# Collecting, merging and finishing the last lone batches within their own trip of the main loop, instead of one trip later

A Trainium2 kernel in Tile, reviewed for correctness before it was run.

## The reference

~~~python
import numpy as np
import jax
import jax.numpy as jnp
def _softmax(x, axis=-1):
    return jax.nn.softmax(x, axis=axis)
def _gelu(x):
    return jax.nn.gelu(x, approximate=True)
def _silu(x):
    return jax.nn.silu(x)
def _sigmoid(x):
    return jax.nn.sigmoid(x)
def _layernorm(x, axis=-1, eps=1e-05):
    m = jnp.mean(x, axis=axis, keepdims=True)
    v = jnp.var(x, axis=axis, keepdims=True)
    return (x - m) / jnp.sqrt(v + eps)
def _scatter_add(tgt, idx, src, axis=0):
    return tgt.at[idx].add(src)
def _segment_sum(src, seg, n):
    return jax.ops.segment_sum(src, seg, n)
kernel_name = 'mk_gnn_preln_d1_gnn_r8_49c34e'
def setup_inputs(seed: int=0):
    np.random.seed(seed)
    _w = jnp.asarray
    def _rec_inputs():
        import jax
        import jax.numpy as jnp
        _gk = jax.random.key(seed)
        x = -0.000202 + 1 * jax.random.normal(jax.random.fold_in(_gk, 1), (12500, 128), jnp.float32)
        _s = jax.random.randint(jax.random.fold_in(_gk, 2), (200000,), 0, 12500, jnp.int32)
        _d = jax.random.randint(jax.random.fold_in(_gk, 3), (200000,), 0, 12500, jnp.int32)
        _loop = jnp.arange(12500, dtype=jnp.int32)
        src = jnp.concatenate([_s, _d, _loop])
        dst = jnp.concatenate([_d, _s, _loop])
        _o = jnp.argsort(dst, stable=True)
        src = src[_o]
        dst = dst[_o]
        edge_attr_64 = 0.000155561 + 1.00019 * jax.random.normal(jax.random.fold_in(_gk, 11), (412500, 64), jnp.float32)
        return (x, src, dst, edge_attr_64)
    x, src, dst, edge_attr_64 = _rec_inputs()
    def _L0_gnn_setup():
        import jax, jax.numpy as jnp
        import numpy as np
        N_NODES, N_EDGES = (6250, 75000)
        NODE_DIM, EDGE_DIM = (128, 64)
        H, HD = (4, 32)
        key = jax.random.key(seed)
        k = jax.random.split(key, 6)
        node_features = jax.random.normal(k[0], (N_NODES, NODE_DIM), jnp.float32)
        edge_indices = jax.random.randint(k[1], (2, N_EDGES), 0, N_NODES, jnp.int32)
        edge_features = jax.random.normal(k[2], (N_EDGES, EDGE_DIM), jnp.float32)
        W_node = jax.random.normal(k[3], (H * HD, NODE_DIM), jnp.float32) / np.sqrt(NODE_DIM).astype(np.float32)
        W_edge = jax.random.normal(k[4], (H * HD, EDGE_DIM), jnp.float32) / np.sqrt(EDGE_DIM).astype(np.float32)
        a = jax.random.normal(k[5], (H, 3 * HD), jnp.float32)
        return {'node_features': node_features, 'edge_indices': edge_indices, 'edge_features': edge_features, 'W_node': W_node, 'W_edge': W_edge, 'a': a}
    _L0_gnn_all = _L0_gnn_setup()
    _L0_gnn_in = {k: v for k, v in _L0_gnn_all.items() if k in ('W_node', 'W_edge', 'a')}
    del _L0_gnn_all
    return {'x': x, 'src': src, 'dst': dst, 'edge_attr_64': edge_attr_64, 'L0_gnn_W_node': _L0_gnn_in['W_node'], 'L0_gnn_W_edge': _L0_gnn_in['W_edge'], 'L0_gnn_a': _L0_gnn_in['a']}
def reference(x, src, dst, edge_attr_64, L0_gnn_W_node, L0_gnn_W_edge, L0_gnn_a):
    import jax
    import jax.numpy as jnp
    def _L0_gnn_ref(node_features, edge_indices, edge_features, W_node, W_edge, a):
        import jax, jax.numpy as jnp
        import numpy as np
        N_NODES, N_EDGES = (6250, 75000)
        NODE_DIM, EDGE_DIM = (128, 64)
        H, HD = (4, 32)
        num_nodes = node_features.shape[0]
        num_edges = edge_indices.shape[1]
        h = (node_features @ W_node.T).reshape(num_nodes, H, HD)
        e = (edge_features @ W_edge.T).reshape(num_edges, H, HD)
        src, tgt = (edge_indices[0], edge_indices[1])
        h_src = h[src]
        h_tgt = h[tgt]
        att_in = jnp.concatenate([h_src, h_tgt, e], axis=-1)
        att = jnp.sum(att_in * a, axis=-1)
        att = jnp.where(att > 0, att, 0.2 * att)
        m = jnp.maximum(jax.ops.segment_max(att, tgt, num_segments=num_nodes), 0.0)
        ex = jnp.exp(att - m[tgt])
        ones = jnp.ones((num_edges,), node_features.dtype)
        deg = jax.ops.segment_sum(ones, tgt, num_segments=num_nodes)
        denom = jax.ops.segment_sum(ex, tgt, num_segments=num_nodes) + (num_edges - deg)[:, None] * jnp.exp(-m)
        w = ex / denom[tgt]
        h_prime = jax.ops.segment_sum(w[:, :, None] * h_src, tgt, num_segments=num_nodes)
        return h_prime.reshape(num_nodes, H * HD)
    edge_index = jnp.stack([src, dst])
    h = jnp.maximum(_layernorm(x, axis=-1), 0.0)
    x = x + _L0_gnn_ref(h, edge_index, edge_attr_64, L0_gnn_W_node, L0_gnn_W_edge, L0_gnn_a)
    return x
_drawn_inputs = setup_inputs
def setup_inputs(seed=0):
    import zlib
    import numpy as np
    out = dict(_drawn_inputs(seed))
    spreads = {}
    factors = {}
    for name, (base, spread) in spreads.items():
        noise = np.random.default_rng([zlib.crc32(name.encode()), seed]).standard_normal(out[name].shape)
        drawn = base * np.exp(spread * noise) if base else spread * noise
        out[name] = jnp.asarray(drawn.astype(out[name].dtype))
    for name, factor in factors.items():
        out[name] = (out[name] * factor).astype(out[name].dtype)
    return out
~~~

## The kernel before

This version passed the check below.

Parts that the change does not touch are left out, as marked.

~~~python
from contextlib import ExitStack
import concourse.bass as bass
import concourse.tile as tile
from concourse import mybir
from concourse.bass import ds
from concourse.masks import make_identity
from concourse._compat import with_exitstack
F32 = mybir.dt.float32
BF16 = mybir.dt.bfloat16
I32 = mybir.dt.int32
U8 = mybir.dt.uint8
AF = mybir.ActivationFunctionType
OP = mybir.AluOpType
AX = mybir.AxisListType
ENG = mybir.EngineType
P = 128
N = 12500
D = 128
E = 412500
K = 64
H = 4
HD = D // H
T = 7
CE = T * P
CT = 2 * T
NCH = -(-E // CE)
LAST = -(-(E - (NCH - 1) * CE) // P)
SB = 4
CB = 2 * SB - 1
NBT = -(-NCH // CB)
ALONE = 4
NSC = -(-(NCH + CB) // 2)
NC2 = NSC * 2
HALF = 4 * P
MB = 2
MC = MB * CB
W = 32
G = 4
RING = 3
AHEAD = 4
EARLY = 5
NB = -(-N // P)
NQ = NB * (P // W)
GB = 7
XB = 9
LOOSE = 4
RAW = (T * CB, XB)
XS = 3
R = 2 * SB * H
NQT = P // R
AW = HD + 3
HB = HD + 1
EROW = H * AW
ROW = EROW + H
SPLIT = 2 * AW
RUN = (G - 1) * ROW + SPLIT
BUF = max(CE, MC * 2 * AW, CB * H * AW)
BANKS = 2
BIG = 2.0**100
ROWSEMS = 8
WIDE = ROW * 4
NODE = H * 4
LEVELS = 5
RINGS = 8192
RL = 32
SPROWS = 96
ACTROWS = 64
EVERY = 4
EPS = 1e-5
def tiles_of(c):
    return 0 if c >= NCH else T if c < NCH - 1 else LAST
def rows_of(c, t):
    return min(P, E - c * CE - t * P)
def chunk_of(b):
    return min(b * CB, NCH)
def by_row(b):
    return (2 if b % EVERY == 0 else 1) if LOOSE < b < NBT - 1 else 0
def merges():
    pairs = [(b, b + MB - 1) for b in range(0, NBT - ALONE, MB)]
    return pairs + [(b, b) for b in range(len(pairs) * MB, NBT)]
def merge_of(b):
    return next((i, j) for i, j in merges() if i <= b <= j)
def chunks_of(first, last):
    return chunk_of(last + 1) - chunk_of(first)
def parts():
    got, b0 = [], 0
    for n in [GB] * (NB // GB - 1) + [GB // 2, GB - GB // 2]:
        last = (b0 + n) * P + 2 * W
        b = next((b for _, b in merges() if chunk_of(b + 1) * CE * N >= last * E), NBT - 1)
        got.append((b0, n, b if b0 + n < NB else NBT - 1))
        b0 += n
    return got
# ... lines 93 to 109 left out
):
    nc = tc.nc
    NG = -(-NC2 // P)
    const = ctx.enter_context(tc.tile_pool(name="const", bufs=1))
    dram = ctx.enter_context(tc.tile_pool(name="dram", bufs=1, space=bass.MemoryType.DRAM))
    padded = dram.tile([NB * P + 1, ROW], F32, name="table")
    table = padded[:NB * P, :]
    table_b = padded.bitcast(U8).rearrange("n c -> (n c)")
    near = dram.tile([NB * P, H], F32, name="near")
    near_b = near.bitcast(U8).rearrange("n c -> (n c)")
    pens = dram.tile([NC2, CE + 1], F32, name="pens")
    ident = const.tile([P, P], F32, name="ident")
    make_identity(nc, ident)
    rsame = const.tile([P, W], F32, name="rsame")
    tsel = const.tile([P, P // W], F32, name="tsel")
    riota = const.tile([P, W], F32, name="riota")
    nc.gpsimd.iota(riota, pattern=[[1, W]], base=0, channel_multiplier=0,
                   allow_small_or_imprecise_dtypes=True)
    eps = const.tile([P, 1], F32, name="eps")
    nc.gpsimd.memset(eps, EPS)
    rcol = const.tile([P, 1], F32, name="rcol")
    pid_c = const.tile([P, 1], I32, name="pid_c")
    nc.gpsimd.iota(pid_c, pattern=[[0, 1]], base=0, channel_multiplier=1)
    floor = const.tile([P, NC2], F32, name="floor")
    acc = const.tile([P, NQ, AW], F32, name="acc")
    lastm = const.tile([P, NC2, 2], F32, name="lastm")
    new = const.tile([P, NC2], F32, name="new")
    shared = const.tile([P, NC2], I32, name="shared")
    q0 = shared[0:1, :]
    row_at = shared[P // 2:P // 2 + NBT - 3, :2 * P]
    least_b = const.tile([1, NC2], I32, name="least_b")
    wa3 = const.tile([P, SB, R], F32, name="wa3")
    ext = const.tile([P, NG, 2], F32, name="ext")
    base = const.tile([1, NC2], F32, name="base")
    bad = const.tile([1, NC2], F32, name="bad")
    left_row = bad[:, :NSC]
    logits = const.tile([P, T, R], F32, name="logits")
    nc.gpsimd.memset(logits, 0.0)
    pen_sb = const.tile([R, CE + 1], F32, name="pen_sb")
    nc.gpsimd.memset(pen_sb, 0.0)
    total = const.tile([1, 1], I32, name="total")
    lw = const.tile([P, CB, W * H], F32, name="lw")
    power = const.tile([P, LEVELS], I32, name="power")
    for k in range(LEVELS):
        nc.vector.memset(power[:, k:k + 1], W >> (k + 1))
    gate = const.tile([P, 1], F32, name="gate")
    carry_m = const.tile([P, 1], F32, name="carry_m")
    nc.gpsimd.memset(carry_m, 0.0)
    carry = const.tile([P, AW - 1], F32, name="carry")
    nc.gpsimd.memset(carry, 0.0)
    near_sems = [tc.alloc_semaphore(f"near{k}") for k in range(2)]
    near_done = [0, 0]
    late_sems, late_done = [tc.alloc_semaphore("late")], [0]
    row_sems = [tc.alloc_semaphore(f"rows{k}") for k in range(ROWSEMS)]
    row_done = [0] * ROWSEMS
    lone_sems = [tc.alloc_semaphore(f"lone{k}") for k in range(ROWSEMS)]
    lone_done = [0] * ROWSEMS
    indices = ctx.enter_context(tc.tile_pool(name="indices", bufs=AHEAD))
    opening = ctx.enter_context(tc.tile_pool(name="ring0", bufs=1))
    second = ctx.enter_context(tc.tile_pool(name="ring1", bufs=1))
    def index(b):
        t = indices.tile([P, CB, 2, T], I32, name="ends")
        nc.sync.dma_start(t.rearrange("p q w t -> p (q w t)"), ends[:, chunk_of(b) * 2 * T:(chunk_of(b) + CB) * 2 * T])
        return t
    with (
        tc.manual_schedule(),
        tc.tile_pool(name="prep3", bufs=2) as p3,
        tc.tile_pool(name="prep1", bufs=1) as p1,
        tc.tile_pool(name="prep2", bufs=2) as p2,
        tc.tile_pool(name="prep_ps1", bufs=1, space=bass.MemoryType.PSUM) as pp1,
        tc.tile_pool(name="prep_ps", bufs=2, space=bass.MemoryType.PSUM) as pps,
    ):
        early = [index(b) for b in range(2)]
        raw = [opening.tile([P, T * CB, ROW], F32, name="hs"), second.tile([P, T * CB, ROW], F32, name="hs")]
# ... lines 184 to 189 left out
        wn = p1.tile([P, D], F32, name="wn")
        nc.scalar.dma_start(wn, w_node)
        we = p1.tile([P, 2, K], F32, name="we")
        for s in range(2):
            nc.scalar.dma_start(we[:, s, :], w_edge)
        ac = p1.tile([P, 3], F32, name="ac")
        nc.scalar.dma_start(ac, a_col)
        first = p1.tile([P, 1], F32, name="first")
        nc.scalar.activation(first, eps, AF.Sqrt)
        pid = p1.tile([P, 1], I32, name="pid")
        nc.vector.tensor_copy(pid, pid_c)
        pr = p1.tile([P, 2], I32, name="pr")
        nc.vector.tensor_scalar(pr[:, 0:1], pid, W - 1, None, op0=OP.bitwise_and)
        nc.vector.tensor_scalar(pr[:, 1:2], pid, 5, None, op0=OP.arith_shift_right)
        prf = p1.tile([P, 2], F32, name="prf")
# ... lines 205 to 210 left out
        wall = p1.tile([P, ROW], F32, name="wall")
        nc.vector.memset(wall, 0.0)
        tn = p1.tile([P, NB, H], F32, name="tn")
        loaded = []
        def load_extents():
            for g in range(NG):
                n = min(P, NC2 - g * P)
                dch = p3.tile([P, XB, D], F32, name="xg", bufs=5).rearrange("p b d -> p (b d)")[:, :CE].bitcast(I32)
                nc.sync.dma_start(dch[:n, :], dstc[g * P:g * P + n, :])
                loaded.append(dch)
        def lines():
            t = p3.tile([P, XB, D], F32, name="xg", bufs=5).rearrange("p b d -> p (b d)")
            return t[:, :NC2], t[:, NC2:2 * NC2]
        def extent(g):
            n = min(P, NC2 - g * P)
            dch = loaded[g]
            pen = p3.tile([P, XB, ROW], F32, name="rows").rearrange("p b d -> p (b d)")[:, :CE + 1]
            rise = p3.tile([P, XB, D], F32, name="xg", bufs=5).rearrange("p b d -> p (b d)")[:, :CE - 1].bitcast(I32)
# ... lines 229 to 238 left out
        def load_rows(b0, n):
# ... lines 240 to 246 left out
            else:
                full = min(n, (N - b0 * P) // P)
                s.x = p3.tile([P, XB, D], F32, name="xg", bufs=5)
# ... lines 250 to 255 left out
            s.stats = p2.tile([P, XB, 2, 3], F32, name="stats", bufs=5)
# ... lines 257 to 262 left out
        def measure(u):
            s = u.s
            for i in range(u.i0, u.i0 + u.m):
                nc.vector.bn_stats(s.stats[:, i, :, :].rearrange("p a b -> p (a b)"), s.x[:, i, :])
            if u is not s.units[-1]:
                return
            n = s.n
            tot = p2.tile([P, XB, 2], F32, name="tot", bufs=5)
            nc.vector.tensor_tensor(tot[:, :n, :], s.stats[:, :n, 0, 1:], s.stats[:, :n, 1, 1:], op=OP.add)
            dif = p2.tile([P, XB], F32, name="dif", bufs=5)
# ... lines 273 to 277 left out
        def root(s):
            n = s.n
            s.rstd = p2.tile([P, XB], F32, name="rstd", bufs=5)
            nc.scalar.activation(s.rstd[:, :n], s.var, AF.Sqrt, bias=eps, scale=1.0 / D)
            rooted.append(s)
        def deviate(s):
            n = s.n
            nc.vector.reciprocal(s.rstd[:, :n], s.rstd[:, :n])
            s.shift = p2.tile([P, XB], F32, name="shift", bufs=5)
            nc.vector.scalar_tensor_tensor(s.shift[:, :n], s.mean2, -0.5, s.rstd[:, :n], op0=OP.mult, op1=OP.mult)
        def normalize(u):
            s = u.s
            u.hn = p2.tile([P, XS, D], F32, name="hn", bufs=3)
            for i in range(u.m):
                k = slice(u.i0 + i, u.i0 + i + 1)
                if i == XS - 1 and u.i0 < 2 * XS:
                    nc.vector.tensor_scalar(u.hn[:, i, :], s.x[:, k, :].rearrange("p b d -> p (b d)"),
                                            s.rstd[:, k], s.shift[:, k], op0=OP.mult, op1=OP.add)
                else:
                    nc.scalar.activation(u.hn[:, i, :], s.x[:, k, :].rearrange("p b d -> p (b d)"), AF.Identity,
                                         scale=s.rstd[:, k], bias=s.shift[:, k])
        def turn(u):
            pt = pps.tile([P, XS, P], F32, name="pt")
# ... lines 301 to 303 left out
        def keep_turned(u):
            u.hT = p2.tile([P, XS, P], F32, name="hT", bufs=3)
            nc.vector.tensor_scalar(u.hT[:, :u.m, :], u.pt[:, :u.m, :], 0.0, None, op0=OP.max)
        def project(u):
            u.ph = pps.tile([P, XS, ROW], F32, name="ph")
            for i in range(u.m):
                nc.tensor.matmul(u.ph[:, i, :], u.hT[:, i, :], wall, start=True, stop=True)
        def keep_rows(u):
            s = u.s
            if u is s.units[0] and not s.raw:
                s.rows = p3.tile([P, XB, ROW], F32, name="rows")
            rows = s.rows[:, u.i0:u.i0 + u.m, :]
            nc.scalar.copy(rows, u.ph[:, :u.m, :])
            nc.vector.memset(rows[:, :, :EROW].rearrange("p b (h k) -> p b h k", h=H)[:, :, :, HD:HD + 2], 1.0)
            return s if u is s.units[-1] and not s.raw else None
        def write(s):
            nc.scalar.dma_start(table[s.b0 * P:(s.b0 + s.n) * P, :].rearrange("(b p) c -> p b c", p=P),
                                s.rows[:, :s.n, :])
            nc.vector.tensor_copy(tn[:, s.b0:s.b0 + s.n, :], s.rows[:, :s.n, EROW:])
        def keep_near():
            pn = pp1.tile([NB, H, P], F32, name="pn")
            for h in range(H):
                nc.tensor.transpose(pn[:, h, :], tn[:, :, h], ident)
            turned = p1.tile([NB, P, H], F32, name="turned")
# ... lines 328 to 349 left out
        a_diag = p1.tile([P, 3, H], F32, name="a_diag")
        nc.vector.tensor_tensor(a_diag, ac[:, :, None].to_broadcast([P, 3, H]),
                                tsel[:, None, :].to_broadcast([P, 3, H]), op=OP.mult)
        pw = pp1.tile([P, D], F32, name="pw")
# ... lines 354 to 356 left out
        pa = pp1.tile([P, 2 * H], F32, name="pw")
# ... lines 358 to 360 left out
        def edge_matrix():
            pe = pp1.tile([P, H], F32, name="pw")
# ... lines 363 to 367 left out
        def chunk_ranges():
# ... lines 369 to 373 left out
            pb = [pp1.tile([P, NC2], F32, name=f"pb{k}") for k in range(2)]
# ... lines 375 to 420 left out
        while k < len(units):
# ... lines 422 to 433 left out
            if k + 2 < len(units):
                turn(units[k + 2])
                u = units[k + 2]
                if u is u.s.units[-1]:
                    load_next()
            full = keep_rows(units[k]) if 0 <= k else None
            for _ in range(1 if k < whole - 4 else 3):
                if done < min(k + ahead + 1, len(units)) and (done < whole or k >= whole - 4):
                    measure(units[done])
                    done += 1
# ... lines 444 to 457 left out
    work = stack.enter_context(tc.tile_pool(name="work", bufs=1))
    rings = [opening, second, stack.enter_context(tc.tile_pool(name="ring2", bufs=1))]
    ps = stack.enter_context(tc.tile_pool(name="ps", bufs=1, space=bass.MemoryType.PSUM))
    bank = ps.tile([P, T * R + W + GB * 4 + MC * 2 + (LEVELS - 1) * T * CB], F32, name="exr")
# ... lines 462 to 466 left out
    z_ps = ps.tile([2 * R, CE], F32, name="z")
    nc.scalar.copy(rows_ps, riota)
    hot = work.tile([P, T, CB, W], F32, name="hot")
    away = work.tile([P, CB * T], I32, name="away")
    odd = work.tile([P, CB * T], I32, name="odd")
    pick = work.tile([P, T, CB, W * H // 2], F32, name="pick")
    class Batch:
        pass
    def load(s):
        c0 = s.c0
        s.eft = work.tile([P, SB, CE], F32, name="eft")
# ... lines 478 to 480 left out
    def load_near(s):
        _, at = nc.values_load_multi_w_load_instructions(
            least_b[0:1, s.c0:s.c0 + s.chunks], engines=[ENG.SP], min_val=0, max_val=(NB * P - W) * NODE,
            skip_runtime_bounds_check_because="a dst is at most N, and N + W at most NB * P")
        for i, v in enumerate(at):
            by_itself(nc.sync.dma_start(
# ... lines 487 to 493 left out
    def choose(s):
# ... lines 495 to 500 left out
        for k in range(LEVELS):
            n = W * H >> (k + 1)
            bit = (bits_ps[:, k, :] if k < LEVELS - 1 else odd).rearrange("p (q t) -> p t q", t=T)[:, :, :s.chunks]
            if k:
                more = pick[:, :, :s.chunks, n:2 * n]
            else:
                more = lw[:, None, :s.chunks, n:].to_broadcast([P, T, s.chunks, n])
            nc.vector.copy_predicated(pick[:, :, :s.chunks, :n], bit[:, :, :, None].to_broadcast([P, T, s.chunks, n]), more)
    def open_rows(s):
        s.hs = raw[s.b] if s.b < 2 else rings[s.b % RING].tile([P, T * CB, ROW], F32, name="hs")
        s.left = P * by_row(s.b)
    def clear_rows(s):
        s.tiles = []
        for t in range(T):
            for q in range(s.chunks):
                if t >= tiles_of(s.c0 + q) or rows_of(s.c0 + q, t) < P:
                    nc.vector.memset(s.hs[:, t * CB + q, :], 0.0)
                if t < tiles_of(s.c0 + q) and t * CB + q >= (RAW[s.b] if s.b < 2 else by_row(s.b)):
                    s.tiles.append((t, q))
    def gather(s, behind=None):
        if behind is not None:
            hold = nc.gpsimd.memset(gate, 0.0)
            tc.add_manual_dep(hold.ins, behind.ins.name,
                              mybir.DependencyInfo(mybir.DependencyClass.Sync, mybir.DependencyReason.DATA))
        for t, q in s.tiles:
            n = rows_of(s.c0 + q, t)
            load = nc.gpsimd.indirect_dma_start(
                out=s.hs[:n, t * CB + q, :], out_offset=None, in_=table[:, :],
                in_offset=bass.IndirectOffsetOnAxis(ap=s.ends[:n, q, 0, t:t + 1], axis=0))
            if s.b == NBT - 1 and t >= EARLY:
                by_itself(load, "late", late_sems, late_done, 0)
            else:
                by_itself(load, f"rows{s.b}", row_sems, row_done, s.b % ROWSEMS)
    def by_itself(load, group, sems, done, k):
# ... lines 535 to 538 left out
    def row_by_row(s, engine, kind, n):
# ... lines 540 to 542 left out
        while last > s.left:
            first = max(s.left, last - RL, (last - 1) // P * P)
            _, at = nc.values_load_multi_w_load_instructions(
                row_at[s.b - 2:s.b - 1, first:last], engines=[kind], min_val=0, max_val=(NB * P - 1) * WIDE,
                skip_runtime_bounds_check_because="a src is below N, and N at most NB * P")
            for i, v in enumerate(at, first):
                by_itself(engine.dma_start(s.hs[i % P:i % P + 1, i // P, :].bitcast(U8),
# ... lines 550 to 564 left out
    def on_half(s, step):
        tc.declare_no_dep(step.ins, group=f"z{s.b + 1}", reason="the next batch has the other 32 partitions")
        tc.add_manual_dep(step.ins, s.made.ins.name, mybir.DependencyInfo(mybir.DependencyClass.Sync, mybir.DependencyReason.DATA))
    def begin(s):
        s.z = z_ps[s.b % 2 * R:(s.b % 2 + 1) * R, :]
        for part in (slice(0, HALF), slice(HALF, CE)):
            for j in range(SB):
                n = P if 2 * j + 1 < CB else K
                s.made = own_half(s, nc.tensor.matmul(s.z[:, part], wa3[:n, j, :], s.eft[:n, j, part],
                                                      start=(j == 0), stop=(j == SB - 1)))
    def mark(s):
        s.hot = hot
        if s.b == NBT - 1:
            s.hot = work.tile([P, SB, CE], F32, name="eft").rearrange("p j e -> p (j e)")[
                :, :T * CB * W].rearrange("p (t q r) -> p t q r", q=CB, r=W)
        dk = work.tile([P, CB * T], I32, name="dk")
        dst = s.ends[:, :, 1, :]
        nc.vector.tensor_scalar(dk.rearrange("p (q t) -> p q t", t=T), dst, W - 1, None, op0=OP.bitwise_and)
        key = work.tile([P, CB * T], F32, name="key")
# ... lines 584 to 591 left out
    def weigh(s, before):
        if s.b:
            landed(nc.vector, f"rows{s.b}", row_sems, row_done, s.b % ROWSEMS,
                   s.hs[:, RAW[1] if s.b == 1 else by_row(s.b):EARLY * CB if s.b == NBT - 1 else T * CB, :],
                   *([s.ends[:, :, :, :]] if s.b < NBT - 1 else []))
        if by_row(s.b):
            landed(nc.vector, f"lone{s.b}", lone_sems, lone_done, s.b % ROWSEMS, s.hs[:, :by_row(s.b), :])
        zst = work.tile([P, T, R], F32, name="zst")
        att = work.tile([P, BUF], F32, name="a")[:R, :CE]
        up = ps.tile([P, BANKS * 512], F32, name="up")[:R, :CE]
        own = s.hs[:, :, :EROW].rearrange("p (t q) (h k) -> p t q h k", t=T, h=H)[:, :, :s.chunks, :, AW - 1]
        def grouped(what, g):
            return what.rearrange("r (t g i) -> r g t i", g=NQT, i=R)[:, g, :, :]
        for t0, t1 in ((0, EARLY), (EARLY, T)) if s.b == NBT - 1 else ((0, T),):
            if t0:
                landed(nc.vector, "late", late_sems, late_done, 0, s.hs[:, EARLY * CB:, :], s.ends[:, :, :, :])
# ... lines 608 to 616 left out
            on_half(s, nc.vector.scalar_tensor_tensor(z, att[:, e0:e1], 0.2, att[:, e0:e1], op0=OP.mult, op1=OP.max))
            if before:
                collect(before, 0)
            on_half(s, nc.vector.tensor_tensor_scan(up[:, e0:e1], s.pen[:, e0:e1], z, up[:, e0 - 1:e0] if e0 else 0.0,
                                                    op0=OP.add, op1=OP.max))
        m = work.tile([P, BUF], F32, name="m")[:R, :CE]
        nc.vector.tensor_tensor_scan(m[:, ::-1], s.pen[:, CE:0:-1], up[:, ::-1], 0.0, op0=OP.add, op1=OP.max)
        on_half(s, nc.vector.tensor_tensor(att, s.z, m, op=OP.subtract))
        both = work.tile([P, 2, T, R], F32, name="both")
        for g in range(NQT):
            nc.scalar.activation(both[g * R:(g + 1) * R, 0, :, :], grouped(att, g), AF.Exp)
        if before:
            collect(before, 1)
        for g in range(NQT):
            nc.vector.scalar_tensor_tensor(both[g * R:(g + 1) * R, 1, :, :], grouped(s.pen[:, 1:], g), -1.0 / BIG,
# ... lines 632 to 635 left out
    def scatter(s):
# ... lines 637 to 642 left out
        for g in range(2):
# ... lines 644 to 648 left out
            pa = ps.tile([P, RUN], F32, name="pa", bufs=3)
# ... lines 650 to 654 left out
    def scatter_few(s, by_chunk):
        for q in range(s.chunks):
# ... lines 657 to 659 left out
            if q % G == 0:
                pa = ps.tile([P, RUN], F32, name="pa", bufs=3)
# ... lines 662 to 668 left out
    def collect(s, g):
        pa = s.sums[g]
        step = G - 1 if s.chunks == CB else G
        first, last = merge_of(s.b)
        if s.b == first and g == 0:
            n = chunks_of(first, last)
            if s.b < NBT - 1:
                r = work.tile([P, AW * (MC + 1)], F32, name="r")
            else:
                r = pick.rearrange("p t q n -> p (t q n)")
            merged[first] = r[:, :AW * (n + 1)].rearrange("p (d c) -> p d c", d=AW)
        for q in range(g * step, min(g * step + G, s.chunks)):
            at = 1 + s.c0 - chunk_of(first) + q
            row = (q - g * step) * W
            for h in range(H):
                k = (q - g * (G - 1)) * ROW + h * AW - g * SPLIT
                if s.chunks < CB:
                    k = h * AW
                if k < 0 or k + AW > RUN:
                    continue
                to = merged[first][h * W:(h + 1) * W, :, at]
                nc.scalar.copy(to, pa[row:row + W, k:k + AW])
    def merge(c0, n, r):
        flat = (AW - 1) * (n + 1)
        f = ps.tile([P, BANKS * 512], F32, name="up")[:, :flat].rearrange("p (d c) -> p d c", d=AW - 1)
        nc.vector.memset(f[:, :, 0], 0.0)
        m = r[:, AW - 1, 1:n + 1]
        run = work.tile([P, MC + 1], F32, name="run")
        nc.vector.tensor_copy(run[:, 0:1], carry_m)
        mc = work.tile([P, MC], F32, name="mc")
# ... lines 699 to 702 left out
        dif = work.tile([P, 2, MC], F32, name="dif")
# ... lines 704 to 707 left out
        scale = work.tile([P, MC], F32, name="scale")
# ... lines 709 to 713 left out
        val = work.tile([P, CE], F32, name="up")[:, :flat].rearrange("p (d c) -> p d c", d=AW - 1)
# ... lines 715 to 718 left out
        put = work.tile([P, BUF], F32, name="a")[:, :MC * 2 * AW].rearrange("p (c j d) -> p c j d", c=MC, j=2)
# ... lines 720 to 734 left out
    def load_chunks(g):
        n = min(P, NC2 - g * P)
        dch = work.tile([P, CE], I32, name="up")
# ... lines 738 to 743 left out
    def count_windows():
        far = work.tile([P, NG], I32, name="far")
        nc.vector.tensor_tensor(far, ext[:, :, 1], ext[:, :, 0], op=OP.subtract)
        nc.vector.tensor_scalar(far, far, 5, None, op0=OP.arith_shift_right)
        more = work.tile([P, NG], F32, name="more")
        nc.vector.tensor_copy(more, far)
        row = ps.tile([P, RUN], F32, name="pa", bufs=3)[:1, :NC2]
# ... lines 751 to 754 left out
    def add_windows(row):
        both = work.tile([1, NC2], F32, name="both")
# ... lines 757 to 759 left out
        sum_f = work.tile([1, 1], F32, name="sum_f")
        nc.vector.tensor_reduce(sum_f, left_row, AX.X, OP.add)
        need = work.tile([P, CE], F32, name="up")[0:1, :NC2]
        nc.vector.memset(need, 0.0)
        for b0, n, b in parts():
            c = chunk_of(b + 1)
            if c < NCH:
                nc.vector.memset(need[:, c:c + 1], float((b0 + n) * (P // W)))
        nc.vector.tensor_tensor(both, q0, need, op=OP.is_lt)
        more_f = work.tile([1, 1], F32, name="more_f")
        nc.vector.tensor_reduce(more_f, both, AX.X, OP.add)
        nc.vector.tensor_scalar(more_f, more_f, 1.0, None, op0=OP.min)
        nc.vector.tensor_tensor(total, more_f, sum_f, op=OP.max)
    held_x = {}
    def load_part(pool, b0, n):
        full = min(n, (N - b0 * P) // P)
        xg = pool.tile([P, GB, D], F32, name="xg")
        nc.sync.dma_start(xg[:, :full, :], x[b0 * P:(b0 + full) * P, :].rearrange("(b p) d -> p b d", p=P))
        if full < n:
            nc.vector.memset(xg[:, full, :], 0.0)
            nc.sync.dma_start(xg[:N - (b0 + full) * P, full, :], x[(b0 + full) * P:N, :])
        return xg
    def finish(pool, psum, tag, em, b0, n, by_act=False):
        q = slice(b0 * 4, (b0 + n) * 4)
        full = min(n, (N - b0 * P) // P)
        left = N - (b0 + full) * P
        xg = held_x.pop(b0, None)
        if xg is None:
            xg = load_part(pool, b0, n)
        em = em[:, :n * 4]
        nc.scalar.activation(em, acc[:, q, AW - 1], AF.Exp, scale=-1.0)
        rest = pool.tile([P, GB * 4], F32, name="rest")[:, :n * 4]
        nc.vector.tensor_scalar(rest, acc[:, q, HD + 1], -1.0, float(E), op0=OP.mult, op1=OP.add)
        nc.vector.tensor_tensor(em, em, rest, op=OP.mult)
        nc.vector.tensor_tensor(em, em, acc[:, q, HD], op=OP.add)
        nc.vector.reciprocal(em, em)
        wgt = pool.tile([P, BUF], F32, name="a")[:, :GB * 4 * HD].rearrange("p (q d) -> p q d", d=HD)
        nc.vector.tensor_tensor(wgt[:, :n * 4, :], acc[:, q, :HD], em[:, :, None].to_broadcast([P, n * 4, HD]),
                                op=OP.mult)
        w4 = wgt.rearrange("p (b s) d -> p b s d", s=4)
        po = psum.tile([P, 2, 512], F32, name=tag)[:, :, :2 * GB * HD].rearrange("p k (h b d) -> p k h b d", h=2, d=HD)
        for h in range(H):
            for s in range(4):
                if by_act:
                    nc.scalar.copy(po[s * W:(s + 1) * W, h // 2, h % 2, :n, :], w4[h * W:(h + 1) * W, :n, s, :])
                    continue
                nc.tensor.matmul(po[s * W:(s + 1) * W, h // 2, h % 2, :n, :],
                                 ident[:, h * W:(h + 1) * W], w4[:, :n, s, :], start=True, stop=True,
                                 tile_position=(0, s * W))
        for k in range(2):
            cols = xg[:, :n, k * 2 * HD:(k + 1) * 2 * HD].rearrange("p b (h d) -> p h b d", d=HD)
            nc.vector.tensor_tensor(cols, po[:, k, :, :n, :], cols, op=OP.add)
        def store():
            nc.sync.dma_start(out[b0 * P:(b0 + full) * P, :].rearrange("(b p) d -> p b d", p=P), xg[:, :full, :])
            if full < n:
                nc.scalar.dma_start(out[(b0 + full) * P:N, :], xg[:left, full, :])
        return store
    batches = {}
    def batch(b):
        if b not in batches:
            s = batches[b] = Batch()
            s.b = b
            s.c0 = chunk_of(b)
            s.chunks = chunk_of(b + 1) - s.c0
        return batches[b]
    stores = []
    def close(s, now):
        first, last = merge_of(s.b)
        if s.b != last:
            return
        merge(chunk_of(first), chunks_of(first, last), merged.pop(first))
        for b0, n, behind in parts():
            if behind == last:
                stores.append(finish(work, ps, "up", em_ps, b0, n, now + 1 < NBT))
    with tc.manual_schedule():
        for k in range(AHEAD):
            batch(k).ends = early[k]
        load_near(batch(0))
        batch(0).hs = raw[0]
        load_pen(batch(0))
        load(batch(0))
        open_rows(batch(1))
        clear_rows(batch(1))
        gather(batch(1))
        begin(batch(0))
        load(batch(1))
        spread(batch(0))
        choose(batch(0))
        begin(batch(1))
        for b in range(NBT - 1):
            s = batch(b)
            batches.pop(b - 2, None)
            before = batches[b - 1] if 1 <= b else None
            if AHEAD <= b + 3 < NBT:
                batch(b + 3).ends = index(b + 3)
            load_near(batch(b + 1))
            if before and merge_of(b - 1)[1] == b - 1:
                for b0, n, behind in parts():
                    if behind == b - 1 and not held_x:
                        held_x[b0] = load_part(work, b0, n)
            if b:
                gather(batch(b + 1), scattered.get(b - 2))
            if b + 2 < NBT:
                load(batch(b + 2))
            if b + 2 < NBT:
                open_rows(batch(b + 2))
            if b:
                more = max(SPROWS, batch(b + 1).left)
                more = row_by_row(batch(b + 1), nc.sync, ENG.SP, more)
                if b + 2 < NBT:
                    row_by_row(batch(b + 2), nc.sync, ENG.SP, min(more, max(0, batch(b + 2).left - ACTROWS)))
            weigh(s, before)
            load_pen(batch(b + 1))
            mark(s)
            for store in stores:
                store()
            stores.clear()
            if b == 4 + NG:
                add_windows(counts)
            scatter(s)
            spread(batch(b + 1))
            if before:
                close(before, b)
            dch = load_chunks(b - 2) if 0 <= b - 2 < NG else None
            choose(batch(b + 1))
            if dch is not None:
                highest(b - 2, dch)
            if b == NBT - 2:
                mark(batch(b + 1))
            if b + 2 < NBT:
                begin(batch(b + 2))
            if b == 2 + NG:
                counts = count_windows()
            if b + 2 < NBT:
                clear_rows(batch(b + 2))
                row_by_row(batch(b + 2), nc.scalar, ENG.Activation, ACTROWS)
        s, before = batch(NBT - 1), batch(NBT - 2)
        for store in stores:
            store()
        stores.clear()
        for b0, n, behind in parts():
            if behind == s.b:
                held_x[b0] = load_part(work, b0, n)
        for g in range(2):
            collect(before, g)
        weigh(s, None)
        scatter(s)
        close(before, NBT - 2)
        for g in range(2):
            collect(s, g)
        close(s, NBT - 1)
        for store in stores:
            store()
    stack.close()
    stack = ctx.enter_context(ExitStack())
    work = stack.enter_context(tc.tile_pool(name="rest", bufs=1))
    ps = stack.enter_context(tc.tile_pool(name="rest_ps", bufs=1, space=bass.MemoryType.PSUM))
    def window():
        down = work.tile([1, NSC], F32, name="down")
        nc.gpsimd.iota(down, pattern=[[-1, NSC]], base=NSC, channel_multiplier=0,
                       allow_small_or_imprecise_dtypes=True)
        neg_big = work.tile([P, 1], F32, name="neg_big")
        nc.vector.memset(neg_big, -BIG)
        ones = work.tile([1, P], F32, name="ones")
        nc.vector.memset(ones, 1.0)
        rsum = work.tile([P, P // W, W], F32, name="rsum")
        nc.vector.tensor_copy(rsum, rsame[:, None, :].to_broadcast([P, P // W, W]))
        tn = work.tile([P, NB, H], F32, name="tn")
        nc.sync.dma_start(tn, table[:, EROW:].rearrange("(b p) h -> p b h", p=P))
        tq = work.tile([P, NQ], F32, name="tq")
        for s in range(P // W):
            ptn = ps.tile([P, NB], F32, name="pz")
            for h in range(H):
                nc.tensor.matmul(ptn[h * W:(h + 1) * W, :], ident[s * W:(s + 1) * W, s * W:(s + 1) * W],
                                 tn[s * W:(s + 1) * W, :, h], start=True, stop=True,
                                 tile_position=(s * W, h * W))
            nc.vector.tensor_copy(tq.rearrange("p (b s) -> p b s", s=P // W)[:, :, s], ptn)
        hit = work.tile([1, NSC], F32, name="hit")
        nc.vector.scalar_tensor_tensor(hit, left_row, 0.0, down, op0=OP.is_gt, op1=OP.mult)
        first = work.tile([1, 1], F32, name="first")
        nc.vector.tensor_reduce(first, hit, AX.X, OP.max)
        sel = work.tile([1, NSC], F32, name="sel")
        nc.vector.tensor_scalar(sel, down, first, None, op0=OP.is_equal)
        got = work.tile([1, 3], F32, name="got")
        rows = [base.rearrange("p (s c) -> p s c", c=2)[:, :, c] for c in range(2)]
        for i, row in enumerate([left_row] + rows):
            nc.vector.tensor_tensor(hit, sel, row, op=OP.mult)
            nc.vector.tensor_reduce(got[:, i:i + 1], hit, AX.X, OP.add)
        nc.vector.tensor_tensor(left_row, left_row, sel, op=OP.subtract)
        start = work.tile([1, 2], F32, name="start")
        nc.vector.scalar_tensor_tensor(start, got[:, 0:1].to_broadcast([1, 2]), float(W), got[:, 1:3],
                                       op0=OP.mult, op1=OP.add)
        none = work.tile([1, 1], F32, name="none")
        nc.vector.tensor_scalar(none, first, 0.0, 1e6, op0=OP.is_equal, op1=OP.mult)
        nc.vector.tensor_scalar(start, start, none, None, op0=OP.add)
        vals = work.tile([1, 3], I32, name="vals")
        nc.vector.tensor_scalar(first, first, -1.0, float(NSC), op0=OP.mult, op1=OP.add)
        nc.vector.tensor_scalar(vals[:, 0:1], first, float(NSC - 1), None, op0=OP.min)
        low = work.tile([1, 2], F32, name="low")
        nc.vector.tensor_scalar(low, start, float(W * (NQ - 2)), 0.0, op0=OP.min, op1=OP.max)
        nc.vector.tensor_copy(vals[:, 1:3], low)
        nc.vector.tensor_scalar(vals[:, 1:3], vals[:, 1:3], 5, None, op0=OP.arith_shift_right)
        sc = nc.values_load(vals[0:1, 0:1], engines=[ENG.SP], min_val=0, max_val=NSC - 1)
        q = [nc.values_load(vals[0:1, 1 + c:2 + c], engines=[ENG.DVE], min_val=0, max_val=NQ - 2)
             for c in range(2)]
        eft = work.tile([P, CE], F32, name="eft")
        nc.sync.dma_start(eft, ef.rearrange("(s p) e -> s p e", p=P)[ds(sc, 1), :, :].rearrange("o p e -> p (o e)"))
        by_step = ends.rearrange("p (s c w t) -> p s c w t", c=2, w=2, t=T)
        src_w = work.tile([P, CT], I32, name="src_w")
        dw = work.tile([P, CT], I32, name="dst_w")
        for c in range(2):
            nc.sync.dma_start(src_w[:, c * T:(c + 1) * T], by_step[:, ds(sc, 1), c, 0, :])
            nc.sync.dma_start(dw[:, c * T:(c + 1) * T], by_step[:, ds(sc, 1), c, 1, :])
        hs = work.tile([P, CT, ROW], F32, name="hs")
        for t in range(CT):
            nc.gpsimd.indirect_dma_start(
                out=hs[:, t, :], out_offset=None, in_=table[:, :],
                in_offset=bass.IndirectOffsetOnAxis(ap=src_w[:, t:t + 1], axis=0))
        hs4 = hs[:, :, :EROW].rearrange("p t (h k) -> p t h k", h=H)
        pst = ps.tile([P, 2], F32, name="pz")
        nc.tensor.matmul(pst, ones, start, start=True, stop=True)
        stc = work.tile([P, 2], F32, name="stc")
        nc.vector.tensor_copy(stc, pst)
        rel = work.tile([P, 2, T], F32, name="rel")
        nc.vector.tensor_tensor(rel, dw.rearrange("p (c t) -> p c t", c=2),
                                stc[:, :, None].to_broadcast([P, 2, T]), op=OP.subtract)
        far = work.tile([P, 2, T], F32, name="far")
# ... lines 987 to 990 left out
        key_w = work.tile([P, CT], F32, name="key_w")
        nc.vector.tensor_tensor(key_w, far.rearrange("p c t -> p (c t)"), dw, op=OP.add)
        sti = work.tile([P, 2], I32, name="sti")
        nc.vector.tensor_copy(sti, stc)
        nc.vector.tensor_scalar(sti, sti, W - 1, None, op0=OP.bitwise_and)
        rem = work.tile([P, 2], F32, name="rem")
        nc.vector.tensor_copy(rem, sti)
        mask = work.tile([P, 2, 2], F32, name="mask")
        nc.vector.tensor_scalar(mask[:, :, 0], rem, rcol, None, op0=OP.is_le)
        nc.vector.tensor_scalar(mask[:, :, 1], rem, rcol, None, op0=OP.is_gt)
        hmask = work.tile([P, 2, H, 2], F32, name="hmask")
        nc.vector.tensor_tensor(hmask, mask[:, :, None, :].to_broadcast([P, 2, H, 2]),
                                tsel[:, None, :, None].to_broadcast([P, 2, H, 2]), op=OP.mult)
        hot = work.tile([P, CT, W], F32, name="hot")
        nc.vector.tensor_tensor(hot, riota[:, None, :].to_broadcast([P, CT, W]),
                                key_w[:, :, None].to_broadcast([P, CT, W]), op=OP.is_equal)
        pen = work.tile([P, CT, W], F32, name="pen")
        nc.scalar.activation(pen, hot, AF.Identity, scale=BIG, bias=neg_big)
        pz = ps.tile([P, CE], F32, name="pz2")
        for part in (slice(0, HALF), slice(HALF, CE)):
            nc.tensor.matmul(pz[:W, part], wa3[:, 0, :], eft[:, part], start=True, stop=True)
        ze = work.tile([W, CE], F32, name="ze")
        nc.vector.tensor_copy(ze, pz[:W, :])
        pzt = ps.tile([P, T, W], F32, name="pz")
        for t in range(T):
            nc.tensor.transpose(pzt[:, t, :], ze[:, t * P:(t + 1) * P], ident[:W, :W])
        z = work.tile([P, CT, H], F32, name="z")
# ... lines 1018 to 1022 left out
        pt = ps.tile([P, 4, P], F32, name="pt")
# ... lines 1024 to 1026 left out
        hot_t = work.tile([P, 4, P], F32, name="hot_t")
        nc.scalar.copy(hot_t, pt)
        fade = work.tile([P, 2, 2], F32, name="fade")
        d = work.tile([P, 2, 2, H, 2], F32, name="d")
        for c in range(2):
            g = work.tile([P, T, H, W], F32, name="g")
# ... lines 1033 to 1035 left out
            pg = ps.tile([P, T * P], F32, name="pg")
            for i in range(T):
                nc.tensor.transpose(pg[:, i * P:(i + 1) * P], g[:, i, :, :].rearrange("p h r -> p (h r)"), ident)
            zmax = work.tile([P, 1], F32, name="zmax")
# ... lines 1040 to 1042 left out
            u = work.tile([P, 2], F32, name="u")
            nc.vector.scalar_tensor_tensor(u, tt, zmax, mask[:, c, :], op0=OP.add, op1=OP.mult)
            tm = work.tile([P, 2, 2], F32, name="tm")
# ... lines 1046 to 1052 left out
        dr = work.tile([P, 2, 2 * H], F32, name="dr")
        nc.vector.tensor_reduce(dr, d.rearrange("p c k h j -> p c (k h) j"), AX.X, OP.add)
        pe = ps.tile([P, CT + 2, 2 * H], F32, name="pe")
# ... lines 1056 to 1058 left out
        bd = work.tile([P, 2, 4, 2 * H], F32, name="bd")
        nc.vector.tensor_tensor(bd, ptm[:, :, None, :].to_broadcast([P, 2, 4, 2 * H]),
                                tsel[:, None, :, None].to_broadcast([P, 2, 4, 2 * H]), op=OP.mult)
        for i, (c, f, w, u) in enumerate(groups):
            end = groups[i + 1][1] if i + 1 < len(groups) and groups[i + 1][0] == c else T
            nc.tensor.matmul(pe[:, c * T + f:c * T + end, :].rearrange("p t k -> p (t k)"),
                             hot_t[:w * W, i, :], bd[:w * W, c, :end - f, :].rearrange("p t k -> p (t k)"),
                             start=True, stop=True)
        att = work.tile([P, CT, H], F32, name="att")
# ... lines 1068 to 1073 left out
        pa = ps.tile([P, 2, H * AW], F32, name="pa")
        pas = work.tile([P, 2, H * AW], F32, name="pas")
        t2 = ps.tile([P, 2, AW], F32, name="pt")
# ... lines 1077 to 1089 left out
        for c in range(2):
            cols = acc[:, ds(q[c], 2), :AW - 1]
            t3 = work.tile([P, 2, AW - 1], F32, name="t3")
# ... lines 1093 to 1097 left out
        rest = work.tile([1, 1], F32, name="left")
        nc.vector.tensor_reduce(rest, left_row, AX.X, OP.max)
        done = work.tile([1, 1], I32, name="done")
        nc.vector.tensor_scalar(done, rest, 0.0, None, op0=OP.is_le)
        rounds = nc.values_load(done[0:1, 0:1], min_val=0, max_val=1)
        with tc.For_i(0, rounds, 1):
            for b0 in range(0, NB, GB):
                finish(work, ps, "pg", ps.tile([P, GB * 4], F32, name="pz"), b0, min(GB, NB - b0))()
# ... lines 1106 to 1108 left out
def kernel(x, src, dst, edge_attr_64, L0_gnn_W_node, L0_gnn_W_edge, L0_gnn_a):
# ... lines 1110 to 1119 left out
    arrays = {
# ... lines 1121 to 1123 left out
        "lone": np.ascontiguousarray(
            s[2 * CB:(NBT - 1) * CB].reshape(NBT - 3, CB, T, P)[:, :2, 0, :]).reshape(NBT - 3, 2 * P),
        "dstc": d.reshape(NC2, CE),
        "ef": np.ascontiguousarray(f).reshape(NC2 * K, CE),
# ... lines 1128 to 1133 left out
    args = [nc.dram_tensor(f"in_{k}", v.shape, mybir.dt.from_np(v.dtype), kind="ExternalInput").ap()
            for k, v in arrays.items()]
    args.append(nc.dram_tensor("out_0", (N, D), F32, kind="ExternalOutput").ap())
# ... lines 1137 to 1141 left out
~~~

## The change

The last `ALONE` batches are merged singly, so nothing requires them to wait a trip for a partner. From `b >= NBT - ALONE` on, each trip collects its own PSUM sums and closes its own merge at the end of the trip, after `choose` and `begin`. The node rows that such a merge completes are prefetched at the top of that same trip. The code after the loop then handles only the final batch, which shortens the serial tail.

~~~diff
--- before.py
+++ after.py
@@ -848,16 +848,16 @@
         begin(batch(1))
         for b in range(NBT - 1):
             s = batch(b)
             batches.pop(b - 2, None)
-            before = batches[b - 1] if 1 <= b else None
+            before = batches[b - 1] if 1 <= b <= NBT - ALONE else None
+            soon = b >= NBT - ALONE
             if AHEAD <= b + 3 < NBT:
                 batch(b + 3).ends = index(b + 3)
             load_near(batch(b + 1))
-            if before and merge_of(b - 1)[1] == b - 1:
-                for b0, n, behind in parts():
-                    if behind == b - 1 and not held_x:
-                        held_x[b0] = load_part(work, b0, n)
+            for b0, n, behind in parts():
+                if (before and behind == b - 1 or soon and behind == b) and not held_x:
+                    held_x[b0] = load_part(work, b0, n)
             if b:
                 gather(batch(b + 1), scattered.get(b - 2))
             if b + 2 < NBT:
                 load(batch(b + 2))
@@ -889,23 +889,24 @@
             if b + 2 < NBT:
                 begin(batch(b + 2))
             if b == 2 + NG:
                 counts = count_windows()
+            if soon:
+                for g in range(2):
+                    collect(s, g)
+                close(s, b)
             if b + 2 < NBT:
                 clear_rows(batch(b + 2))
                 row_by_row(batch(b + 2), nc.scalar, ENG.Activation, ACTROWS)
-        s, before = batch(NBT - 1), batch(NBT - 2)
+        s = batch(NBT - 1)
         for store in stores:
             store()
         stores.clear()
         for b0, n, behind in parts():
             if behind == s.b:
                 held_x[b0] = load_part(work, b0, n)
-        for g in range(2):
-            collect(before, g)
         weigh(s, None)
         scatter(s)
-        close(before, NBT - 2)
         for g in range(2):
             collect(s, g)
         close(s, NBT - 1)
         for store in stores:
~~~

## The check

The check is the build for the chip, then a run in the instruction-level simulator with its race detector on. The run must end, and the outputs must be finite and agree with the reference within bounds. The ways it can end:

A. it passes
B. a data race: two accesses to the same memory (SBUF, PSUM or DRAM) that nothing orders, a PSUM bank conflict among them
C. a semaphore race: a wait that different increments can meet, or an increment or clear that is not ordered with a wait and can change what the wait sees
D. deadlock or hang: instructions wait on each other for ever, whether the build finds the cycle, the simulator stops, or the run times out
E. NaN or inf turns up in an output or on the way
F. wrong values: finite, but they differ from the reference by more than the check allows
G. a read of memory that was never written or still holds another tile's data, or an access out of bounds
H. the build refuses the kernel: no space, an operand or instruction that the hardware rules do not allow, or a check of the builder such as low-precision accumulation
I. the chip stops the program with an error

## The review, before the run

**Numbers.** `NCH` = 461, `NBT` = 66 and `NBT - ALONE` = 62. `merges()` gives the pairs (0,1) to (60,61), then 62, 63, 64 and 65 alone. The loop runs b = 0..64, and `soon` holds for 62, 63 and 64.

**Which batch is collected when.**
- Trip 62 has `before` = 61, collects it inside `weigh`, closes (60,61), then collects and closes 62.
- Trips 63 and 64 have `before = None` and handle themselves. The epilogue handles 65.
- Each batch is collected once and merged once, in the old order, so `carry`, `carry_m` and the updates of `acc` keep their sequence.

**`r`, one slot.** The tile of pair (60,61) is read by `merge` in `close(before, 62)` before `collect(62, 0)` takes a new one. Each later tile is merged before the next is taken. Batch 65 still uses `pick`, after `weigh` and `scatter`. Safe.

**`pa`, three slots.** Each full batch uses two. Batch 61's are copied out in `weigh(62)` before `scatter(62)`, and later ones are copied out at the end of their own trip. Safe.

**Tags `up` and `a`, one slot each.** `weigh`, `merge` and `finish` take them strictly one after another in the written order, also with two closes in trip 62. Safe.

**Numerics.** Part 91 is finished after merge 63 and before merge 64, as before. The `need` test in `add_windows` uses the same `parts()`. `by_act` stays true for it (63 + 1 < 66). Safe.

**Row gathers, `ends`, `hs`, semaphores.** The order of gathers and `landed` waits is unchanged, and so are the increment counts. Moving ScalarE copies of `pa` adds no semaphore.

**`xg`, the least trusted place.** `load_part` does `xg = pool.tile([P, GB, D], F32, name="xg")` in `work`, which is opened with `bufs=1`. One tile can therefore live at a time, and it lives until its `store()` has read it. The owners in the tail follow from `parts()`:
- b0 = 84, n = 7: `last` = 11712, which needs at least 431.4 chunks. `chunk_of(60)` = 420 and `chunk_of(62)` = 434, so it lies behind 61.
- b0 = 91, n = 3: `last` = 12096, which needs at least 445.5 chunks. `chunk_of(63)` = 441 and `chunk_of(64)` = 448, so it lies behind 63.
- b0 = 94, n = 4: behind 65.

Traced through the trips:
- Trip 62 top: `behind == b - 1`, so `xg` for part 84 is loaded. `close(before, 62)` calls `finish`, pops it from `held_x` and appends its `store` to `stores`. Nothing in that trip runs `stores` afterwards.
- Trip 63 top: `soon and behind == b` matches part 91. `held_x` is empty, because the pop came in `finish`, not in the store. `load_part(work, 91, 3)` therefore writes a new `xg`.
- Part 84's `store()` comes only after `weigh`, `load_pen` and `mark` of trip 63.

The load of part 91 needs the slot of part 84. That slot is released only after `nc.sync.dma_start(out[...], xg[:, :full, :])`, which is written later. Both DMAs are on `nc.sync`, inside `tc.manual_schedule()`. If the written order is kept, SP stops at the load and never reaches the store that would free it.

The guard `not held_x` does not cover a tile that is finished but not yet stored. The old code was safe because part 91 was loaded at trip 64, one trip after the store of part 84. Earlier closes fall on even trips, stores on the following odd trip, and the next load on an even trip at the earliest.

The later handovers are fine. Part 91 is finished at the end of trip 63 and stored in trip 64. Part 94 is loaded after the loop, once `stores` has been drained.

The only escape would be a scheduler that moves the ready store ahead of the blocked load. A manual schedule makes that unlikely. The slot cycle should be reported at build.

Chances: A 9%, B 2%, C 1%, D 79%, E 1%, F 2%, G 3%, H 3%, I 0%.

Forecast: D

## The result

The version deadlocked.

~~~text
DeadlockException: Deadlock detected!
Tile xg_50920 (needed by I-50921, InstDMACopy from kernel.py::777) is waiting for a slot of tag 'xg' (without tag= or offset=, a tile's tag is its name) of pool 'work' (bufs=1); all of that tag's slots are held by xg_49981.
If the tiles on a line above must be live at the same time, raise bufs= for their tag or give some of them another tag.
  line 1138, in kernel: with tile.TileContext(nc) as tc:
~~~

## The repair

A later version passed the same check. Against the failing version:

~~~diff
--- before.py
+++ after.py
@@ -848,21 +848,22 @@
         begin(batch(1))
         for b in range(NBT - 1):
             s = batch(b)
             batches.pop(b - 2, None)
             before = batches[b - 1] if 1 <= b <= NBT - ALONE else None
             soon = b >= NBT - ALONE
             if AHEAD <= b + 3 < NBT:
                 batch(b + 3).ends = index(b + 3)
             load_near(batch(b + 1))
-            for b0, n, behind in parts():
-                if (before and behind == b - 1 or soon and behind == b) and not held_x:
-                    held_x[b0] = load_part(work, b0, n)
+            if before and merge_of(b - 1)[1] == b - 1:
+                for b0, n, behind in parts():
+                    if behind == b - 1 and not held_x:
+                        held_x[b0] = load_part(work, b0, n)
             if b:
                 gather(batch(b + 1), scattered.get(b - 2))
             if b + 2 < NBT:
                 load(batch(b + 2))
             if b + 2 < NBT:
                 open_rows(batch(b + 2))
             if b:
                 more = max(SPROWS, batch(b + 1).left)
                 more = row_by_row(batch(b + 1), nc.sync, ENG.SP, more)
@@ -885,18 +886,21 @@
             if dch is not None:
                 highest(b - 2, dch)
             if b == NBT - 2:
                 mark(batch(b + 1))
             if b + 2 < NBT:
                 begin(batch(b + 2))
             if b == 2 + NG:
                 counts = count_windows()
             if soon:
+                for b0, n, behind in parts():
+                    if behind == b and not held_x:
+                        held_x[b0] = load_part(work, b0, n)
                 for g in range(2):
                     collect(s, g)
                 close(s, b)
             if b + 2 < NBT:
                 clear_rows(batch(b + 2))
                 row_by_row(batch(b + 2), nc.scalar, ENG.Activation, ACTROWS)
         s = batch(NBT - 1)
         for store in stores:
             store()
~~~

## Which parts matter

Each of these was run through the same check:

- only the part of the repair at lines 857 to 859 (from `for b0, n, behind in parts():`) of the failing version: passed the check
- only the part of the repair at lines 894 to 894 (from `for g in range(2):`) of the failing version: deadlocked, as before

## Why

**The lines.** The fault is in the prefetch at the top of each trip:

`if (before and behind == b - 1 or soon and behind == b) and not held_x:`
`held_x[b0] = load_part(work, b0, n)`

The new clause `soon and behind == b` moves one prefetch a trip earlier. `load_part` takes a tile named `xg` from `work`, which is opened with `bufs=1`. Only one `xg` can be live. It stays live until its `store()` has read it.

**The arithmetic.** `NCH` = 461, `CB` = 7 and `NBT` = 66, so `soon` holds for trips 62, 63 and 64. The single merges are 62, 63, 64 and 65. By `parts()`:
- The part at b0 = 84 needs at least 431.4 chunks and lies behind 61 (`chunk_of(62)` = 434).
- The part at b0 = 91 needs at least 445.5 chunks and lies behind 63 (`chunk_of(64)` = 448).
- The part at b0 = 94 lies behind 65.

**The order of events, as written.**
1. At the top of trip 62, `behind == b - 1` loads part 84 into `xg`.
2. Late in trip 62, `close(before, b)` runs `finish`. This pops part 84 from `held_x` and appends its `store` to `stores`. Nothing later in that trip runs `stores`.
3. At the top of trip 63, part 91 matches `behind == b`. `held_x` is empty, so `load_part` asks for a second `xg`.
4. Only after `weigh`, `load_pen` and `mark` of trip 63 does `for store in stores:` store part 84.

The holder is part 84's tile, written first. The waiter is part 91's load, written next. The store that would free the holder is written after the waiter. The load and that store are both `nc.sync` DMAs under `tc.manual_schedule()`, so the load waits for a slot whose last reader stands behind it.

The message agrees. `xg_50920` waits while `xg_49981` holds the only slot. Line 777, counted from the printed line marks, is the first `nc.sync.dma_start` in `load_part`. By `parts()`, trip 63 is the only trip whose early load meets an unstored tile, so the two tiles are those of parts 91 and 84.

The guard `not held_x` does not help. It asks whether a loaded tile still awaits `finish`, not whether a finished tile still awaits its store.

**The repair.** The part at lines 857 to 859 restores the old condition at the top of the trip. With it alone the kernel passed. At trip 63 `before` is `None`, so nothing is loaded early. Part 91 is then loaded inside `finish` through `if xg is None:`, after trip 63 has stored part 84. This is a cure: in code order the slot's last read now precedes its next write. No check is weakened and no buffer is added.

The part at line 894 alone deadlocked as before, because the load at the top of trip 63 was still there. In the full repair it loads part 91 just before `collect(s, g)`, a little earlier than `finish` would. It is safe there because that trip's stores have already been issued. It plays no part in removing the deadlock.

The rest of the change stayed in the passing version: collecting and closing a batch within its own trip, `before` set to `None` in the tail, and the shorter epilogue. None of that is at fault.

**Not settled.** The message names a slot and two tiles, not a trip or a queue. That the wait closes through the order of the sync queue is read from the code. Raising `bufs=` for `xg`, or draining `stores` before the prefetch, might also work; not run.

## On a chip

The build refused the kernel, so no program with this fault would reach a chip. The cycle is real in the written order all the same: a sync queue that waited for the slot would never reach the store that frees it, and without that wait the load of part 91 could overwrite part 84's finished rows before they were stored. This rests on the code and the tool message; no chip run is shown.

## The review in hindsight

The review was right in both the letter and the place. The deciding step was to follow `xg` past `finish` to its last reader: "Nothing in that trip runs `stores` afterwards." Together with the chunk counts that put part 84 behind 61 and part 91 behind 63, this set the new load at the top of trip 63 ahead of the old tile's store.

The review also saw why the guard fails: "The guard `not held_x` does not cover a tile that is finished but not yet stored." The second run agrees that the early load is the fault, since the kernel still deadlocked while that load stayed at the top.

It compared with the old timing as well, load at trip 64 against store at trip 63, which shows what the change took away. The step it left open was whether the store could be scheduled ahead of the blocked load. It judged that unlikely, and the build reported the deadlock. No real flaw shows in the argument.

## What to carry to other kernels

When a change moves a prefetch earlier, find the last reader of the tile that already holds the slot, including stores deferred to a later trip, and check that this reader is written before the new load. A guard that tracks "loaded but not used" does not track "used but not stored". Work out with real trip numbers which items the moved load touches: a schedule that alternates load and store trips can break at the one place where the rhythm changes, here the step from paired to single merges.
